# A change to a kernel

A Trainium2 kernel in raw Bass. Each change is traced through the code before it is run; then its result is given, and at the end why.

## The kernel

This version passes the check below. Parts that the changes do not touch are left out, as marked.

~~~python
import math
from contextlib import ExitStack
import concourse.bass as bass
from concourse import mybir
ALU = mybir.AluOpType
ACT = mybir.ActivationFunctionType
AX = mybir.AxisListType
F32 = mybir.dt.float32
F16 = mybir.dt.float16
I32 = mybir.dt.int32
P = 128
TC = 512
TPC = TC // P
EPS = 1e-5
HD = 16
UNITS = 4
GF = UNITS * HD
LAMBDA_INIT = 0.8 - 0.6 * math.exp(-0.3 * 11)
HALF = 64
Q_PARTS = (0, 0, 1)
K_PARTS = (0, 1, 0)
KR = HD * len(Q_PARTS)
KM = KR + 2
LIFT = 3
ONE = 2.0 ** 15
def diff_attention_moe(nc, x, Wq, Wk, Wv, Wo, lq1, lk1, lq2, lk2, gamma, beta, rn_g, rn_b,
                       router_w, router_b, ln_g, ln_b, w1, b1, w2, b2, out):
    NB, S, D = x.shape
    T = NB * S
    KD = D // P
    E, _, I = w1.shape
    IC = I // P
    G = D // HD // 2
    CH = S // TC
    KB = S // P
    NT = T // P
    NCH = T // TC
    assert D == 256 and S == 2048 and E == 8 and I == 1024 and KB == 16 and CH == 4
    qd = nc.dram_tensor("q_parts", (NB * G, 2, CH, HD * UNITS, TC), F16, kind="Internal").ap()
    kd = nc.dram_tensor("k_parts", (NB * G, 2, HD * UNITS, S), F16, kind="Internal").ap()
    md = nc.dram_tensor("max_rows", (2, 32, P), F16, kind="Internal").ap()
    od = nc.dram_tensor("attended", (NB * G, P, S), F32, kind="Internal").ap()
    x1d = nc.dram_tensor("x1", (T + P, D), F32, kind="Internal").ap()
    combd = nc.dram_tensor("expert_shares", (T * E, 1), F32, kind="Internal").ap()
    xhd = nc.dram_tensor("xh", (T, D), F32, kind="Internal").ap()
    lgd = nc.dram_tensor("logits", (P, NT, E), F32, kind="Internal").ap()
    TS = P
    USED = (2 * T + E * (TS - 1)) // TS
    NTL = USED + USED % 2
    with ExitStack() as top:
# ... lines 51 to 56 stand in the diff
        stage_join(nc, locals())
        W1 = top.enter_context(nc.sbuf_tensor("W1", [P, E, KD, I], F32))
        b1c = top.enter_context(nc.sbuf_tensor("b1c", [P, E, IC], F32))
        b2s = top.enter_context(nc.sbuf_tensor("b2s", [P, E, D], F32))
        owner_i = top.enter_context(nc.sbuf_tensor("owner_i", [P, NTL], I32))
        routes = top.enter_context(nc.sbuf_tensor("routes", [P, NTL, 3], I32))
        ln_cols = top.enter_context(nc.sbuf_tensor("ln_cols", [P, 2, E, KD], F32))
        stage_route(nc, locals())
        stage_experts(nc, locals())
    stage_finish(nc, locals())
def opener(nc, ctx):
    return (lambda n, s, d: ctx.enter_context(nc.sbuf_tensor(n, s, d)),
# ... lines 69 to 85 stand in the diff
        half_exp = sb("half_exp", [1, 2], I32)
        lean = sb("lean", [1, 2], I32)
        lifted = sb("lifted", [1, 2], I32)
        lift_bits = sb("lift_bits", [1, 2], I32)
        one_row = sb("one_row", [1, P], F32)
        lift = sb("lift", [P, 2], F32)
# ... lines 92 to 133 stand in the diff
            nc.gpsimd.memset(ident[:], 0.0).then_inc(zeroed, 1)
# ... lines 135 to 200 stand in the diff
                                    ).then_inc(lift_chain, 1)
            dve.wait_ge(lift_chain, 2)
            for m in range(2):
                nc.vector.tensor_tensor(lean[:, m:m + 1], half_exp[:, 1 - m:2 - m], half_exp[:, m:m + 1],
                                        ALU.subtract).then_inc(lift_chain, 1)
            dve.wait_ge(lift_chain, 4)
            nc.vector.tensor_scalar(lifted[:], lean[:], float(127 + LIFT), None, ALU.add).then_inc(lift_chain, 1)
            dve.wait_ge(lift_chain, 5)
# ... lines 209 to 215 stand in the diff
                    for h in range(2):
                        nc.vector.tensor_scalar(
# ... lines 218 to 230 stand in the diff
    RS = RC * KB
    LAG = 2
    AHEAD = KB + 6 + LAG
    CUT = 2 * KB - AHEAD
    RING = 4 * UNITS
    KC = S // TC
# ... lines 237 to 245 stand in the diff
        row_max = sb("row_max", [P, 16], F32)
        neg_max = sb("neg_max", [P, 16], F32)
        max_parts = sb("max_parts", [P, 2, 16], F16)
# ... lines 249 to 258 stand in the diff
        max_loaded = [sem(f"max_loaded{i}") for i in range(2)]
        att_stored = [sem(f"att_stored{i}") for i in range(2)]
        gate_pool, gate_dve = sem("gate_pool"), sem("gate_dve")
        ROWS = [(h, i) for i in range(len(Q_PARTS)) for h in range(2)]
        QKD = 16 * 2 * len(ROWS)
        MXD = 16 * 2
        FIRST = UNITS * LAG
        CT = UNITS * KB
        ring, spare = [0, 1, 2], 3
        tile_bank, tile_after, att_bank, att_after = {}, {}, [], []
        for lc in range(RC):
            att_bank.append(spare)
            for i in range(FIRST + CT * lc, FIRST + CT * (lc + 1)):
                tile_bank[i] = ring[(i - FIRST) % CT % 3]
            oldest = (CT - 2) % 3
            ring, spare = [ring[(oldest + 1) % 3], ring[(oldest + 2) % 3], spare], ring[oldest]
        assert ring == [0, 1, 2] and spare == 3
        for i in range(FIRST):
            tile_bank[i] = tile_bank[i + UNITS * RS]
        last = {}
        for i in range(UNITS * RS + FIRST):
            if i >= FIRST and (i - FIRST) % CT == 0:
                lc = (i - FIRST) // CT
                att_after.append(last[att_bank[lc]])
                last[att_bank[(lc - 1) % RC]] = "attended"
            tile_after[i] = last.get(tile_bank[i])
            last[tile_bank[i]] = i
        def at(h, i):
            return slice(HALF * h + HD * i, HALF * h + HD * (i + 1))
        block = ctx.enter_context(nc.Block())
        @block.sync
        def _(sp):
            for s in (pv_done, att_copied, *max_done, *max_loaded, *att_stored):
                sp.sem_inc(s, 1)
            q_rows = qd.rearrange("g s c (h d u) t -> g s h d c u t", h=2, d=HD)
            k_rows = kd.rearrange("g s (h d u) t -> g s h d u t", h=2, d=HD)
            def load_qk(p, g):
                for h, i in ROWS:
                    sp.dma_start(Q[p][at(h, i)].rearrange("d c u t -> d c (u t)"),
                                 q_rows.rearrange("g s h d c u t -> g s h d c (u t)")[g, Q_PARTS[i], h]
                                 ).then_inc(qk_loaded[p], 16)
                    sp.dma_start(K[p][at(h, i)].rearrange("d u t -> d (u t)"),
                                 k_rows.rearrange("g s h d u t -> g s h d (u t)")[g, K_PARTS[i], h]
                                 ).then_inc(qk_loaded[p], 16)
            def load_max(done, lc):
                p, c = lc // CH % 2, lc % CH
                sp.wait_ge(max_blocks_ready, done)
                sp.dma_start(md[lc % 2].rearrange("i (b q) -> b i q", q=32), max_blocks[lc % 2][:]
                             ).then_inc(max_rows_written, 16)
                sp.wait_ge(max_rows_written, 16 * done)
                for h in range(2):
# ... lines 310 to 323 stand in the diff
                    sp.wait_ge(att_copied, it * RC + lc + 2)
                    sp.dma_start(od.rearrange("(i p) r (c t) -> i p c r t", p=2, c=CH)[it, lc // CH, lc % CH],
                                 att[lc % 2][:]).then_inc(att_stored[lc % 2], 16)
                sp.wait_ge(pv_done, it * RS + 1)
                load_qk(1, it * 2 + 1)
                for lc in range(RC):
                    if lc > 0:
                        store_att(lc - 1)
                    if lc == CH:
                        load_qk(0, (it * 2 + 2) % (NB * G))
                    load_max(it * RC + lc + 2, lc + 1)
                store_att(RC - 1)
            for p in range(2):
                sp.wait_ge(att_stored[p], 16 * PAIRS * CH + 1)
                sp.wait_ge(max_loaded[p], MXD * (PAIRS * CH + (p == 0)) + 1)
# ... lines 339 to 357 stand in the diff
                pool.wait_ge(row_max_ready, done)
                if not first:
                    pool.wait_ge(max_blocks_ready, done - 1)
                pool.sem_inc(gate_pool, 1)
                nc.gpsimd.tensor_scalar(max_parts[:, 0, :], row_max[:], -1.0 / ONE, None, ALU.mult
                                        ).then_inc(high_ready, 1)
                nc.gpsimd.tensor_scalar(neg_max[:], row_max[:], -1.0 / ONE, None, ALU.mult
                                        ).then_inc(high_ready, 1)
                pool.wait_ge(high_ready, 2 * done)
                pool.sem_inc(gate_pool, 1)
                nc.gpsimd.tensor_tensor(max_parts[:, 1, :], neg_max[:], max_parts[:, 0, :], ALU.subtract
                                        ).then_inc(max_parts_ready, 1)
            cut_maxima(1, True)
            with pool.Fori(0, PAIRS) as it:
                for lc in range(RC):
                    if lc % CH == 0:
                        pool.wait_ge(pv_done, it * RS + lc * KB + 1)
                        pool.sem_inc(gate_pool, 1)
                        if lc == 0:
                            copy_v(1, it * 2 + 1)
                        else:
                            copy_v(0, (it * 2 + 2) % (NB * G))
                    cut_maxima(it * RC + lc + 2)
        @block.tensor
        def _(pe):
            def score_pair(item, lc, at_pair):
                p, c, b = lc // CH % 2, lc % CH, at_pair % 2
                up, t, kc = at_pair // 16, at_pair // KC % TPC, at_pair % KC
                pe.wait_ge(max_done[b], item + 1)
                for h in range(2):
                    r = slice(HALF * h, HALF * h + KR)
# ... lines 389 to 398 stand in the diff
                i = 4 * ls + u
                p, c, kb = ls % RS // (CH * KB), ls % RS // KB % CH, ls % KB
                if tile_after[i] == "attended":
                    pe.wait_ge(att_copied, attended + 1)
                elif tile_after[i] is not None:
                    pe.wait_ge(exp_done, base + tile_after[i] + 1)
                r = slice(HALF * (u % 2), HALF * (u % 2) + KM)
                nc.tensor.matmul(banks[tile_bank[i]][:], K[p][r, u // 2, kb * P:(kb + 1) * P],
                                 Q[p][r, c, u // 2, :], start=True, stop=True).then_inc(scoresT_ready, 1)
            pe.wait_ge(max_loaded[0], MXD + 1)
            for ls in range(LAG):
                for u in range(UNITS):
                    scores_of(0, ls, u)
            with pe.Fori(0, PAIRS) as it:
                for lc in range(RC):
                    for kb in range(KB):
                        j = lc * KB + kb
                        ahead = (j + AHEAD) % RS
                        item = it * RS + j + AHEAD
                        if ahead == CH * KB:
                            pe.wait_ge(qk_loaded[1], QKD * (it + 1))
                        if ahead == 0:
                            pe.wait_ge(qk_loaded[0], QKD * (it + 1))
                        if kb == KB - LAG:
                            pe.wait_ge(max_loaded[(lc + 1) % 2], MXD * (it * CH + (lc + 1) // 2 + 1) + 1)
                        def weigh(s, part):
                            wp, wk = s // KB // CH, s % KB
                            if part == 0:
                                if wk == 0:
                                    pe.wait_ge(exp_done, it * 4 * RS + att_after[s // KB] + 1)
                                else:
                                    pe.wait_ge(exp_done, it * 4 * RS + 4 * s + 4)
                                if s % (CH * KB) == 0:
                                    pe.wait_ge(v_copied, 2 * it + wp + 1)
                            for u in range(UNITS):
                                q = slice(TC // 2 * part, TC // 2 * (part + 1))
                                mm = nc.tensor.matmul(banks[att_bank[s // KB]][32 * u:32 * u + 32, q], V[wp][:, wk, u // 2, :],
                                                      probs[:, 4 * s % RING + u, q],
                                                      start=(wk == 0 and part == 0), stop=(wk == KB - 1), skip_group_check=True)
                            if part == 1:
                                mm.then_inc(pv_done, 1)
                        weigh(j, 0)
                        score_pair(item, ahead // KB, ahead % KB * 2)
# ... lines 442 to 444 left out
                        score_pair(item, ahead // KB, ahead % KB * 2 + 1)
# ... lines 446 to 448 left out
        def _(act):
            def exps(base, ls):
                for u in range(UNITS):
                    i = 4 * ls + u
                    act.wait_ge(scoresT_ready, base + i + 1)
                    nc.scalar.activation(probs[:, i % RING, :], banks[tile_bank[i]][:], ACT.Exp,
                                         scale=SCALE).then_inc(exp_done, 1)
            def copy_att(it, lc):
                act.wait_ge(pv_done, it * RS + (lc + 1) * KB + 1)
                act.wait_ge(att_stored[lc % 2], 16 * (it * CH + lc // 2) + 1)
                nc.scalar.copy(att[lc % 2][:], banks[att_bank[lc]][:]).then_inc(att_copied, 1)
            for ls in range(LAG):
                exps(0, ls)
            with act.Fori(0, PAIRS) as it:
                for j in range(RS):
                    act.wait_ge(pv_done, it * RS + max(j, 1))
                    exps(it * 4 * RS, j + LAG)
                    if j % KB == KB - 1:
                        copy_att(it, j // KB)
        @block.vector
        def _(dve):
            def maxima(item, lc, i, between=None):
                for b in range(2):
# ... lines 472 to 475 left out
                    nc.vector.tensor_reduce(half_max[lc % 2][:, :, up, t, kc], scores[:, b], AX.X, ALU.max
                                            ).then_inc(max_done[b], 1)
            def take_maxima(items, lc):
                dve.wait_ge(max_done[1], items + 1)
                dve.sem_inc(gate_dve, 1)
                nc.vector.tensor_reduce(row_max[:], half_max[lc % 2][:].rearrange("p h u t k -> p (h u t) k"),
                                        AX.X, ALU.max).then_inc(row_max_ready, 1)
            def turn_maxima(done, lc, loaded):
                dve.wait_ge(max_parts_ready, done)
                dve.wait_ge(max_loaded[lc % 2], loaded + 1)
                dve.sem_inc(gate_dve, 1)
                nc.vector.transpose(max_blocks[lc % 2][:], max_parts[:].rearrange("p s i -> p (s i)")
                                    ).then_inc(max_blocks_ready, 1)
            for i in range(AHEAD):
                between = None
                if i == KB:
                    between = lambda: take_maxima(KB, 0)
                if i == KB + 1:
                    between = lambda: turn_maxima(1, 0, 0)
                maxima(i, i // KB, i % KB, between)
            with dve.Fori(0, PAIRS) as it:
                for lc in range(RC):
                    for kb in range(KB):
                        ahead = (lc * KB + kb + AHEAD) % RS
                        item = it * RS + lc * KB + kb + AHEAD
                        between = None
                        if kb == CUT:
                            between = lambda: take_maxima(it * RS + (lc + 2) * KB, lc + 1)
                        if kb == CUT + 1:
                            between = lambda: turn_maxima(it * RC + lc + 2, lc + 1, MXD * (it * CH + (lc + 1) // 2))
                        maxima(item, ahead // KB, ahead % KB, between)
class Chain:
    def __init__(self, eng, sem, base=0):
        self.eng, self.sem, self.base, self.n = eng, sem, base, 0
    def add(self, ins):
        ins.then_inc(self.sem, 1)
        self.n += 1
    def wait(self):
        self.eng.wait_ge(self.sem, self.base + self.n)
def stage_join(nc, a):
    x, Wo, od, x1d, xhd, lgd = (a[n] for n in ("x", "Wo", "od", "x1d", "xhd", "lgd"))
    lams = [a[n] for n in ("lq1", "lk1", "lq2", "lk2")]
    gamma, beta, rn_g, rn_b, router_w, router_b = (a[n] for n in ("gamma", "beta", "rn_g", "rn_b", "router_w", "router_b"))
    NB, CH, KD, G, D, E, S, ident = (a[n] for n in ("NB", "CH", "KD", "G", "D", "E", "S", "ident"))
    NU = G * UNITS
    TPC = 8
    TC = TPC * P
    CH = a["S"] // TC
    NL = 4 + 1 + 3 + 4
    with ExitStack() as ctx:
        sb, ps, sem = opener(nc, ctx)
        wo = sb("wo", [P, KD, D], F32)
        lam_in = sb("lam_in", [P, 4, HD], F32)
        lam_mul = sb("lam_mul", [P, 2, HD], F32)
# ... lines 530 to 544 left out
        heads = sb("heads", [P, G, TC], F32)
        rcp = sb("rcp", [P, TPC, NU], F32)
        rcc = sb("rcc", [P, TPC, NU], F32)
        scaled = sb("scaled", [P, 2, NU, HD], F32)
# ... lines 549 to 554 left out
        xhT = sb("join_xhT", [P, KD, TC], F32)
# ... lines 556 to 570 left out
        (consts_loaded, setup_chain, coef_ones, lam_summed, lam_exped, rw_scaled, rw_turned, rw_ready,
         in_loaded, x_used, turned, scaled_ready, att_ready, att_turned, attT_ready, y_ready, z_ready,
         zs_ready, ln_chain, x1_ready, xh_ready, xh_turned, xhT_ready, logits_ready, lgs_ready,
         out_stored) = (sem("j_" + n) for n in names)
        W2, w2, w2_loaded = a["W2"], a["w2"], sem("j_w2_loaded")
        half_set, j_gate_pool, j_gate_dve = sem("j_half_set"), sem("j_gate_pool"), sem("j_gate_dve")
        var_ready, ve_ready, rs_ready = ([sem(f"j_{n}{i}") for i in range(3)] for n in ("var", "ve", "rs"))
        NC = NB * CH
        block = ctx.enter_context(nc.Block())
        @block.sync
        def _(sp):
            for s in (turned, x_used, scaled_ready, zs_ready, att_ready, attT_ready, z_ready,
                      lgs_ready, xhT_ready, out_stored, logits_ready):
                sp.sem_inc(s, 1)
            def row(v, n, parts=P):
                return v.rearrange("(o d) -> o d", o=1).to_broadcast((parts, n))
# ... lines 587 to 591 left out
            consts += [(lam_in[:, i, :], row(l, HD)) for i, l in enumerate(lams)]
            assert len(consts) == NL
            for dst, src in consts:
                sp.dma_start(dst, src).then_inc(consts_loaded, 16)
            def load_chunk(n):
                b, c = n // CH, n % CH
                sp.dma_start(heads[:], od.rearrange("(b g) p (c t) -> b c p g t", b=NB, c=CH)[b, c]
# ... lines 599 to 604 left out
            with sp.Fori(0, NB) as b:
                with sp.Fori(0, CH) as c:
                    n = b * CH + c
                    sp.wait_ge(turned, TPC * (n + 1) + 1)
                    sp.wait_ge(x_used, TPC * (n + 1) + 1)
                    load_chunk((n + 1) % NC)
                    sp.wait_ge(x1_ready, TPC * (n + 1))
                    sp.dma_start(x1d[0:NB * S].rearrange("(p b c j) d -> b c p j d", b=NB, j=TPC, p=P)[b, c], x1[:]
                                 ).then_inc(out_stored, 16)
                    sp.wait_ge(xh_ready, TPC * (n + 1))
                    sp.dma_start(xhd.rearrange("(p b c j) d -> b c p j d", b=NB, j=TPC, p=P)[b, c], xh[:]
                                 ).then_inc(out_stored, 16)
                    sp.wait_ge(lgs_ready, TPC * (n + 1) + 1)
                    sp.dma_start(lgd.rearrange("p (b c j) e -> b c p j e", b=NB, c=CH)[b, c], lgs[:]
                                 ).then_inc(out_stored, 16)
            sp.wait_ge(out_stored, 48 * NC + 1)
            sp.wait_ge(in_loaded, 32 * (NC + 1))
            sp.wait_ge(w2_loaded, 16 * E)
        @block.gpsimd
        def _(pool):
# ... lines 625 to 628 left out
            with pool.Fori(0, NC) as n:
# ... lines 630 to 633 left out
                for j in range(TPC):
                    pool.wait_ge(scaled_ready, TPC * n + j + 2)
                    s = scaled[:, j % 2].rearrange("p (h c) d -> p h c d", c=2)
                    nc.gpsimd.tensor_tensor(att[:, j, :].rearrange("p (h d) -> p h d", d=HD), s[:, :, 0, :],
                                            s[:, :, 1, :], ALU.add).then_inc(att_ready, 1)
                def rsqrt(i, tiles):
                    pool.wait_ge(var_ready[i], TPC * n + tiles.stop)
                    pool.sem_inc(j_gate_pool, 1)
                    nc.gpsimd.tensor_scalar(ve[i][:, tiles.start:tiles.stop], mv[i][:, tiles.start:tiles.stop, 1],
                                            EPS, None, ALU.add).then_inc(ve_ready[i], 1)
                    pool.wait_ge(ve_ready[i], TPC // len(tiles) * n + tiles.stop // len(tiles))
                    nc.gpsimd.tensor_tensor(rs[i][:, tiles.start:tiles.stop], ve[i][:, tiles.start:tiles.stop],
                                            minus_half[:, tiles.start:tiles.stop], ALU.pow).then_inc(rs_ready[i], 1)
# ... lines 647 to 649 left out
        def _(act):
            act.wait_ge(lam_summed, 1)
            nc.scalar.activation(lam_exp[:], lam_sum[:], ACT.Exp).then_inc(lam_exped, 1)
            with act.Fori(0, NC) as n:
                for j in range(TPC):
                    act.wait_ge(att_turned, TPC * n + j + 1)
                    nc.scalar.copy(attT[:, j, :], turn[j % 2][:, 0:D]).then_inc(attT_ready, 1)
# ... lines 657 to 663 left out
        def _(pe):
            pe.wait_ge(rw_scaled, 1)
            for k in range(KD):
                mm = nc.tensor.transpose(turn[0][:, k * E:(k + 1) * E], rw_rows[:, k * P:(k + 1) * P], ident[0:E, 0:E])
            mm.then_inc(rw_turned, 1)
            pe.wait_ge(rw_ready, 1)
            with pe.Fori(0, NC) as n:
                pe.wait_ge(in_loaded, 32 * (n + 1))
                for j in range(TPC):
                    pe.wait_ge(scaled_ready, TPC * n + max(j - 1, 0) + 1)
                    for g in range(G):
                        mm = nc.tensor.transpose(token_major[j % 2][:, g * UNITS:(g + 1) * UNITS, :],
                                                 heads[:, g, j * P:(j + 1) * P], ident[:])
                    mm.then_inc(turned, 1)
                pe.wait_ge(xhT_ready, TPC * n + 1)
                pe.wait_ge(lgs_ready, TPC * n + 1)
                def turn_att(j):
                    pe.wait_ge(att_ready, TPC * n + j + 2)
                    pe.wait_ge(attT_ready, TPC * n + max(j - 1, 0) + 1)
                    for k in range(KD):
                        mm = nc.tensor.transpose(turn[j % 2][:, k * P:(k + 1) * P], att[:, j, k * P:(k + 1) * P],
                                                 ident[:])
                    mm.then_inc(att_turned, 1)
                def turn_xh(j):
                    pe.wait_ge(xh_ready, TPC * n + j + 1)
                    pe.wait_ge(xhT_ready, TPC * n + max(j - 1, 0) + 1)
                    for k in range(KD):
                        mm = nc.tensor.transpose(turn[j % 2][:, k * P:(k + 1) * P], xh[:, j, k * P:(k + 1) * P],
                                                 ident[:])
                    mm.then_inc(xh_turned, 1)
                turn_att(0)
                for j in range(TPC):
# ... lines 696 to 700 left out
                    for k in range(KD):
                        mm = nc.tensor.matmul(product(j), attT[:, j, k * P:(k + 1) * P], wo[:, k, :],
                                              start=(k == 0), stop=(k == KD - 1), skip_group_check=True)
                    mm.then_inc(y_ready, 1)
                pe.wait_ge(z_ready, TPC * (n + 1) + 1)
                turn_xh(0)
                for j in range(TPC):
# ... lines 708 to 712 left out
                    for k in range(KD):
                        mm = nc.tensor.matmul(product(j)[:, 0:E], xhT[:, k, j * P:(j + 1) * P], rw_T[:, k, :],
                                              start=(k == 0), stop=(k == KD - 1), skip_group_check=True)
                    mm.then_inc(logits_ready, 1)
        @block.vector
        def _(dve):
# ... lines 719 to 722 left out
            nc.vector.tensor_reduce(lam_sum[:], lam_mul[:], AX.X, ALU.add).then_inc(lam_summed, 1)
# ... lines 724 to 741 left out
            with dve.Fori(0, NC) as n:
                chain = Chain(dve, ln_chain, n * LINKS)
                def layernorm(i, src, dst, done, before, tiles=range(TPC)):
# ... lines 745 to 748 left out
                    dve.sem_inc(j_gate_dve, 1)
                    for j in tiles:
                        nc.vector.bn_aggr(mv[i][:, j, :], st[i][:, j, :]).then_inc(var_ready[i], 1)
                    dve.wait_ge(var_ready[i], TPC * n + tiles[-1] + 1)
                    dve.wait_ge(rs_ready[i], TPC // len(tiles) * n + tiles.stop // len(tiles))
                    for j in tiles:
                        nc.vector.tensor_scalar(dst[:, j, :], src(j), mv[i][:, j, 0:1], rs[i][:, j:j + 1],
                                                ALU.subtract, ALU.mult).then_inc(done, 1)
# ... lines 757 to 767 left out
                for pair in (range(j, j + 2) for j in range(0, TPC, 2)):
# ... lines 769 to 772 left out
                    dve.sem_inc(j_gate_dve, 1)
# ... lines 774 to 792 left out
def stage_route(nc, a):
    lgd, ln_g, ln_b, b1, b2, owner_i, routes, ln_cols, b1c, b2s, combd = (
        a[n] for n in ("lgd", "ln_g", "ln_b", "b1", "b2", "owner_i", "routes", "ln_cols", "b1c", "b2s", "combd"))
    NT, KD, IC, E, T, TS, NTL, D, ident = (a[n] for n in ("NT", "KD", "IC", "E", "T", "TS", "NTL", "D", "ident"))
    W1, w1 = a["W1"], a["w1"]
    TM = T // TS
    with ExitStack() as ctx:
        sb, ps, sem = opener(nc, ctx)
# ... lines 801 to 816 left out
        both = sb("both", [P, NT, E], F32)
# ... lines 818 to 821 left out
        tiles = sb("tiles", [P, E], F32)
        ends = [sb(f"ends{i}", [P, E], F32) for i in range(2)]
        base = sb("base", [P, E], F32)
# ... lines 825 to 856 left out
        (loaded, rows_loaded, ones_set, upper_set, consts_set, chain_sem, gap_ready, eg_ready,
         both_ready, counted_ready, turned_ready, hot_ready, coded_ready,
         comb_ready, comb_stored, w1_loaded, b2_loaded) = (sem("r_" + n) for n in names)
# ... lines 860 to 877 left out
        def _(pool):
            nc.gpsimd.memset(ones[:], 1.0).then_inc(ones_set, 1)
            pool.wait_ge(ones_set, 1)
# ... lines 881 to 898 left out
        def _(pe):
# ... lines 900 to 907 left out
            for r in range(2):
                for t in range(NT):
                    pe.wait_ge(hot_ready, 2 * (r * NT + t + 1))
                    mm = nc.tensor.matmul(coded[:, 0:NTL], row_hot[:, r, t, :], tile_hot[:, r, t, :],
                                          start=(r == 0 and t == 0), stop=(r == 1 and t == NT - 1))
            mm.then_inc(coded_ready, 1)
# ... lines 914 to 1004 left out
def stage_experts(nc, a):
    xhd, x1d, combd, W1, W2, b1c, b2s, owner_i, routes, ln_cols = (
        a[n] for n in ("xhd", "x1d", "combd", "W1", "W2", "b1c", "b2s", "owner_i", "routes", "ln_cols"))
    KD, IC, D, E, I, USED, ident = (a[n] for n in ("KD", "IC", "D", "E", "I", "USED", "ident"))
# ... lines 1009 to 1011 left out
    with ExitStack() as ctx:
        sb, ps, sem = opener(nc, ctx)
# ... lines 1014 to 1022 left out
        pxT = ps("e_xT", [P, TC], F32)
        pre = ps("pre", [P, IC, P], F32)
        py = [ps(f"py{i}", [P, TC], F32) for i in range(2)]
        names = ("cur_ready", "gate", "turned", "xgT_ready", "pre_ready", "u_ready", "h_ready", "py_ready", "y_ready",
                 "ys_ready", "added", "w1_ready")
        (cur_ready, gate, turned, xgT_ready, pre_ready, u_ready, h_ready, py_ready, y_ready,
         ys_ready, added, w1_ready) = (sem("e_" + n) for n in names)
        xg_loaded = [sem(f"e_xg_loaded{i}") for i in range(XB)]
        part_loaded = [sem(f"e_part_loaded{i}") for i in range(XB)]
# ... lines 1032 to 1044 left out
        def _(sp):
            for s in (y_ready, ys_ready):
                sp.sem_inc(s, 2)
            sp.wait_ge(added, 16 * USED)
        @block.gpsimd
        def _(pool):
            def take_routes(n, i, tiles=XB):
                nc.gpsimd.tensor_copy(cur[i][:, 0:tiles, :], routes[:, bass.ds(n, tiles), :]).then_inc(cur_ready, 1)
# ... lines 1053 to 1060 left out
            def step(n, it, q, left):
                if left >= FAR:
# ... lines 1063 to 1067 left out
                    pool.sem_inc(gate, 1)
# ... lines 1069 to 1072 left out
                pool.sem_inc(gate, 1)
# ... lines 1074 to 1079 left out
            pool.sem_inc(gate, 1)
# ... lines 1081 to 1084 left out
        def _(pe):
            def turn_rows(n, it, q):
                pe.wait_ge(xg_loaded[q], 16 * (it + 1))
                for k in range(KD):
                    mm = nc.tensor.transpose(pxT[:, k * P:(k + 1) * P], xg[q][:, k * P:(k + 1) * P], ident[:])
                mm.then_inc(turned, 1)
            def times_w1(n, p):
                pe.wait_ge(w1_ready, n + 1)
                pe.wait_ge(xgT_ready, KD * (n + 1))
                for c in range(IC):
                    for k in range(KD):
                        mm = nc.tensor.matmul(pre[:, c, :], w1[p][:, k, c * P:(c + 1) * P],
                                              xgT[p][:, k * P:(k + 1) * P], start=(k == 0), stop=(k == KD - 1))
                mm.then_inc(pre_ready, 1)
            def step(n, it, q, left):
# ... lines 1100 to 1108 left out
                for c in range(IC):
                    mm = nc.tensor.matmul(py[p][:, 0:D], h[p][:, c, :],
                                          W2[:, bass.ds(e, 1), c, :], start=(c == 0), stop=(c == IC - 1))
                mm.then_inc(py_ready, 1)
# ... lines 1113 to 1175 left out
def stage_finish(nc, a):
    x1d, out, NT, T, D = (a[n] for n in ("x1d", "out", "NT", "T", "D"))
    FT = TPC
    NC = NT // FT
    with ExitStack() as ctx:
        sb, ps, sem = opener(nc, ctx)
# ... lines 1182 to 1186 left out
        half_set, st_ready, var_ready, ve_ready, rs_ready, fin_ready, gate_pool, gate_dve = (
            sem("f_" + n) for n in ("half_set", "st_ready", "var_ready", "ve_ready", "rs_ready", "fin_ready",
                                    "gate_pool", "gate_dve"))
        z_loaded = [sem(f"f_z_loaded{n}") for n in range(NC)]
        stored = sem("f_stored")
        block = ctx.enter_context(nc.Block())
        @block.sync
        def _(sp):
            for n in range(NC):
                sp.dma_start(z[:, n], x1d[0:T].rearrange("(p n j) d -> n p j d", p=P, n=NC)[n]).then_inc(z_loaded[n], 16)
            for n in range(NC):
                sp.wait_ge(fin_ready, FT * (n + 1))
                sp.dma_start(out.rearrange("b (c j p) d -> (b c) p j d", j=FT, p=P)[n], fin[:, n]).then_inc(stored, 16)
            sp.wait_ge(stored, 16 * NC)
        @block.gpsimd
        def _(pool):
            nc.gpsimd.memset(minus_half[:], -0.5).then_inc(half_set, 1)
            pool.wait_ge(half_set, 1)
            for n in range(NC):
                pool.wait_ge(var_ready, FT * (n + 1))
                pool.sem_inc(gate_pool, 1)
# ... lines 1208 to 1211 left out
        def _(dve):
            def moments(n):
# ... lines 1214 to 1217 left out
                dve.sem_inc(gate_dve, 1)
# ... lines 1219 to 1251 left out
~~~

## The check

Each version is built for the chip and then run in the instruction-level simulator with its race detector on. The run must end, and the outputs must be finite and agree with the reference within bounds. A version can fail by a data race, a semaphore race, a deadlock, NaN or inf, wrong values, a read of memory that it has not written, or a refusal by the build. The simulator fills memory that was never written with NaN and refuses most reads of bytes that still belong to an earlier tile.

## Change 1, to the kernel above

~~~diff
--- before.py
+++ after.py
@@ -51,6 +51,9 @@
         ident = top.enter_context(nc.sbuf_tensor("ident", [P, P], F32))
         with ExitStack() as held:
             values = held.enter_context(nc.sbuf_tensor("values", [P, NB * G, KB, 2 * HD], F32))
+            Q = [held.enter_context(nc.sbuf_tensor(f"Q{i}", [P, CH, 2, TC], F16)) for i in range(2)]
+            K = [held.enter_context(nc.sbuf_tensor(f"K{i}", [P, 2, S], F16)) for i in range(2)]
+            V = [held.enter_context(nc.sbuf_tensor(f"V{i}", [P, KB, 2, 32], F32)) for i in range(2)]
             stage_project(nc, locals())
             stage_attend(nc, locals())
         W2 = top.enter_context(nc.sbuf_tensor("W2", [P, E, IC, D], F32))
@@ -69,17 +72,19 @@
             lambda n, s, d: ctx.enter_context(nc.psum_tensor(n, s, d)),
             lambda n: ctx.enter_context(nc.semaphore(n)))
 def stage_project(nc, a):
-    x, Wq, Wk, Wv, qd, kd, values = (a[n] for n in ("x", "Wq", "Wk", "Wv", "qd", "kd", "values"))
+    x, Wq, Wk, Wv, qd, kd, values, Q, K, V = (a[n] for n in ("x", "Wq", "Wk", "Wv", "qd", "kd", "values", "Q", "K", "V"))
     NB, CH, KD, G, D, ident = (a[n] for n in ("NB", "CH", "KD", "G", "D", "ident"))
     MC = 2 * D // P
     ITEMS = 2 * MC
+    NC = NB * CH
+    TURN_AT = ITEMS // 2
     with ExitStack() as ctx:
         sb, ps, sem = opener(nc, ctx)
         wraw = sb("wraw", [P, KD, 2, 2 * D], F32)
         wqk = sb("wqk", [P, KD, 2, 2 * D], F32)
         wv = sb("wv", [P, KD, D], F32)
         xs = sb("xs", [P, TPC, D], F32)
-        xT = sb("xT", [P, KD, TC], F32)
+        xT = [sb(f"xT{i}", [P, KD, TC], F32) for i in range(2)]
         parts = sb("parts", [P, 4, 2, TC], F16)
         w_peak = sb("w_peak", [P, 2], F32)
         peak = sb("peak", [1, 2], F32)
@@ -92,42 +97,61 @@
         pxT = [ps(f"pxT{i}", [P, TC], F32) for i in range(KD)]
         pj = [ps(f"pj{i}", [P, TC], F32) for i in range(4)]
         pv = [ps(f"pv{i}", [P, 2, D], F32) for i in range(2)]
-        names = ("w_loaded", "zeroed", "ident_ready", "row_set", "wqk_ready", "x_loaded",
+        names = ("wqk_loaded", "wv_loaded", "zeroed", "ident_ready", "row_set", "wqk_ready", "x_loaded",
                  "x_turned", "xT_ready", "proj_ready", "hi_ready", "lo_ready", "v_ready", "values_ready",
-                 "w_peaked", "peaks_turned", "lift_chain", "lift_bits_ready", "lift_spread", "lift_ready")
-        (w_loaded, zeroed, ident_ready, row_set, wqk_ready, x_loaded, x_turned, xT_ready,
+                 "w_peaked", "peaks_turned", "lift_chain", "lift_bits_ready", "lift_spread", "lift_ready",
+                 "ones_set", "v_zeroed", "v_ones_set", "group_loaded")
+        (wqk_loaded, wv_loaded, zeroed, ident_ready, row_set, wqk_ready, x_loaded, x_turned, xT_ready,
          proj_ready, hi_ready, lo_ready, v_ready, values_ready, w_peaked, peaks_turned, lift_chain,
-         lift_bits_ready, lift_spread, lift_ready) = (sem(n) for n in names)
+         lift_bits_ready, lift_spread, lift_ready, ones_set, v_zeroed, v_ones_set, group_loaded) = (sem(n) for n in names)
         parts_stored = [sem(f"parts_stored{i}") for i in range(4)]
+        ROWS = [(h, i) for i in range(len(Q_PARTS)) for h in range(2)]
         block = ctx.enter_context(nc.Block())
         @block.sync
         def _(sp):
-            for s in (x_turned, xT_ready, v_ready, values_ready, lo_ready, *parts_stored):
-                sp.sem_inc(s, 1)
-            sp.dma_start(wraw[:, :, 0, :], Wq.rearrange("(k p) f -> p k f", p=P)).then_inc(w_loaded, 16)
-            sp.dma_start(wraw[:, :, 1, :], Wk.rearrange("(k p) f -> p k f", p=P)).then_inc(w_loaded, 16)
-            sp.dma_start(wv[:], Wv.rearrange("(k p) f -> p k f", p=P)).then_inc(w_loaded, 16)
             def load_x(n):
                 sp.dma_start(xs[:], x.rearrange("b (c j p) d -> (b c) p j d", j=TPC, p=P)[n]).then_inc(x_loaded, 16)
+            def load_first_group():
+                for s in range(4):
+                    sp.wait_ge(parts_stored[s], 32 * CH * (ITEMS // 4))
+                sp.wait_ge(ones_set, 4)
+                q_rows = qd.rearrange("g s c (h d u) t -> g s h d c u t", h=2, d=HD)
+                k_rows = kd.rearrange("g s (h d u) t -> g s h d u t", h=2, d=HD)
+                for h, i in ROWS:
+                    r = slice(HALF * h + HD * i, HALF * h + HD * (i + 1))
+                    sp.dma_start(Q[0][r].rearrange("d c u t -> d c (u t)"),
+                                 q_rows.rearrange("g s h d c u t -> g s h d c (u t)")[0, Q_PARTS[i], h]
+                                 ).then_inc(group_loaded, 16)
+                    sp.dma_start(K[0][r].rearrange("d u t -> d (u t)"),
+                                 k_rows.rearrange("g s h d u t -> g s h d (u t)")[0, K_PARTS[i], h]
+                                 ).then_inc(group_loaded, 16)
+            sp.dma_start(wraw[:, :, 0, :], Wq.rearrange("(k p) f -> p k f", p=P)).then_inc(wqk_loaded, 16)
+            sp.dma_start(wraw[:, :, 1, :], Wk.rearrange("(k p) f -> p k f", p=P)).then_inc(wqk_loaded, 16)
             load_x(0)
-            with sp.Fori(0, NB) as b:
-                with sp.Fori(0, CH) as c:
-                    n = b * CH + c
-                    sp.wait_ge(x_turned, n + 2)
-                    load_x((n + 1) % (NB * CH))
-                    for i in range(ITEMS):
-                        sp.wait_ge(lo_ready, n * ITEMS + i + 2)
-                        if i < MC:
-                            dst = qd.rearrange("(b g) s c r t -> b c g r s t", b=NB)
-                        else:
-                            dst = kd.rearrange("(b g) s r (c t) -> b c g r s t", b=NB, c=CH)
-                        for h in range(2):
-                            g = 2 * (i % MC) + h
-                            sp.dma_start(
-                                dst[b, c, g], parts[64 * h:64 * h + 64, i % 4, :, :]).then_inc(parts_stored[i % 4], 16)
+            sp.dma_start(wv[:], Wv.rearrange("(k p) f -> p k f", p=P)).then_inc(wv_loaded, 16)
+            for n in range(NC):
+                b, c = n // CH, n % CH
+                if n == 0:
+                    sp.wait_ge(x_turned, 1)
+                    load_x(1)
+                for i in range(ITEMS):
+                    if i == TURN_AT and n + 2 < NC:
+                        sp.wait_ge(x_turned, n + 2)
+                        load_x(n + 2)
+                    if i == TURN_AT and n == CH:
+                        load_first_group()
+                    sp.wait_ge(lo_ready, n * ITEMS + i + 1)
+                    if i < MC:
+                        dst = qd.rearrange("(b g) s c r t -> b c g r s t", b=NB)
+                    else:
+                        dst = kd.rearrange("(b g) s r (c t) -> b c g r s t", b=NB, c=CH)
+                    for h in range(2):
+                        g = 2 * (i % MC) + h
+                        sp.dma_start(
+                            dst[b, c, g], parts[64 * h:64 * h + 64, i % 4, :, :]).then_inc(parts_stored[i % 4], 16)
             for stored in parts_stored:
-                sp.wait_ge(stored, 32 * NB * CH * (ITEMS // 4) + 1)
-            sp.wait_ge(x_loaded, 16 * (NB * CH + 1))
+                sp.wait_ge(stored, 32 * NC * (ITEMS // 4))
+            sp.wait_ge(group_loaded, 16 * 2 * len(ROWS))
         @block.gpsimd
         def _(pool):
             nc.gpsimd.memset(one_row[:], 1.0).then_inc(row_set, 1)
@@ -135,66 +159,100 @@
             pool.wait_ge(zeroed, 1)
             nc.gpsimd.affine_select(out=ident[:], in_=ident[:], compare_op=ALU.not_equal, fill=1.0, base=0,
                                     pattern=[[-1, P]], channel_multiplier=1).then_inc(ident_ready, 1)
+            pool.wait_ge(ident_ready, 1)
+            for i in range(2):
+                for h in range(2):
+                    nc.gpsimd.memset(K[i][HALF * h + 32:HALF * h + 64], ONE).then_inc(ones_set, 1)
+            pool.wait_ge(ones_set, 4)
+            for i in range(2):
+                nc.gpsimd.memset(V[i][:], 0.0).then_inc(v_zeroed, 1)
+            pool.wait_ge(v_zeroed, 2)
+            for i in range(2):
+                nc.gpsimd.memset(V[i][:, :, :, HD:HD + 1], 1.0).then_inc(v_ones_set, 1)
         @block.scalar
         def _(act):
-            with act.Fori(0, NB) as b:
-                with act.Fori(0, CH) as c:
-                    n = b * CH + c
-                    act.wait_ge(x_turned, n + 2)
-                    act.wait_ge(v_ready, 2 * n + 1)
-                    for k in range(KD):
-                        nc.scalar.copy(xT[:, k, :], pxT[k][:]).then_inc(xT_ready, 1)
-                    for i in range(ITEMS):
-                        act.wait_ge(proj_ready, n * ITEMS + i + 1)
-                        act.wait_ge(parts_stored[i % 4], 32 * (n * (ITEMS // 4) + i // 4) + 1)
-                        nc.scalar.copy(parts[:, i % 4, 0, :], pj[i % 4][:]).then_inc(hi_ready, 1)
-                    for j in range(TPC):
-                        act.wait_ge(v_ready, 2 * n + j // 2 + 2)
-                        nc.scalar.copy(values[:, bass.ds(b * G, G), bass.ds(c * TPC + j, 1), :]
-                                       .rearrange("p g o f -> p g (o f)"),
-                                       pv[j // 2][:, j % 2, :].rearrange("p (g f) -> p g f", g=G)
-                                       ).then_inc(values_ready, 1)
+            def copy_xT(n):
+                act.wait_ge(x_turned, n + 1)
+                if n >= 2:
+                    act.wait_ge(proj_ready, ITEMS * (n - 1))
+                    act.wait_ge(v_ready, 2 * (n - 1))
+                for k in range(KD):
+                    nc.scalar.copy(xT[n % 2][:, k, :], pxT[k][:]).then_inc(xT_ready, 1)
+            def copy_values(n):
+                b, c = n // CH, n % CH
+                for j in range(TPC):
+                    act.wait_ge(v_ready, 2 * n + j // 2 + 1)
+                    nc.scalar.copy(values[:, b * G:(b + 1) * G, c * TPC + j, :],
+                                   pv[j // 2][:, j % 2, :].rearrange("p (g f) -> p g f", g=G)
+                                   ).then_inc(values_ready, 1)
+            copy_xT(0)
+            copy_values(0)
+            for n in range(NC):
+                for i in range(ITEMS):
+                    if i == TURN_AT and n + 1 < NC:
+                        copy_xT(n + 1)
+                    act.wait_ge(proj_ready, n * ITEMS + i + 1)
+                    done = n * (ITEMS // 4) + i // 4
+                    if done > 0:
+                        act.wait_ge(parts_stored[i % 4], 32 * done)
+                    nc.scalar.copy(parts[:, i % 4, 0, :], pj[i % 4][:]).then_inc(hi_ready, 1)
+                if n >= 1:
+                    copy_values(n)
         @block.tensor
         def _(pe):
-            pe.wait_ge(ident_ready, 1)
-            pe.wait_ge(w_peaked, 2)
-            for m in range(2):
-                mm = nc.tensor.transpose(pv[0][0:1, 0, m * P:(m + 1) * P], w_peak[:, m:m + 1], ident[:])
-            mm.then_inc(peaks_turned, 1)
-            pe.wait_ge(lift_bits_ready, 1)
-            pe.wait_ge(row_set, 1)
-            nc.tensor.matmul(pv[1][:, 0, 0:2], one_row[:], lift_bits[:].bitcast(F32), start=True, stop=True
-                             ).then_inc(lift_spread, 1)
-            pe.wait_ge(wqk_ready, 4 * KD)
-            with pe.Fori(0, NB * CH) as n:
+            def turn_x(n):
                 pe.wait_ge(x_loaded, 16 * (n + 1))
-                pe.wait_ge(xT_ready, KD * n + 1)
+                if n >= 1:
+                    pe.wait_ge(xT_ready, KD * n)
                 for k in range(KD):
                     for j in range(TPC):
                         mm = nc.tensor.transpose(pxT[k][:, j * P:(j + 1) * P], xs[:, j, k * P:(k + 1) * P], ident[:])
                 mm.then_inc(x_turned, 1)
-                pe.wait_ge(xT_ready, KD * (n + 1) + 1)
-                for i in range(ITEMS):
-                    pe.wait_ge(lo_ready, n * ITEMS + max(i - 3, 0) + 1)
+            def times_wv(n, tiles):
+                for j in tiles:
+                    if n >= 1 and j % 2 == 0:
+                        pe.wait_ge(values_ready, TPC * (n - 1) + j + 2)
                     for k in range(KD):
-                        mm = nc.tensor.matmul(pj[i % 4][:], wqk[:, k, i // MC, (i % MC) * P:(i % MC + 1) * P],
-                                              xT[:, k, :], start=(k == 0), stop=(k == KD - 1))
-                    mm.then_inc(proj_ready, 1)
-                pe.wait_ge(values_ready, TPC * n + 1)
-                for j in range(TPC):
-                    for k in range(KD):
-                        mm = nc.tensor.matmul(pv[j // 2][:, j % 2, :], xT[:, k, j * P:(j + 1) * P], wv[:, k, :],
+                        mm = nc.tensor.matmul(pv[j // 2][:, j % 2, :], xT[n % 2][:, k, j * P:(j + 1) * P], wv[:, k, :],
                                               start=(k == 0), stop=(k == KD - 1), skip_group_check=True)
                     if j % 2 == 1:
                         mm.then_inc(v_ready, 1)
+            pe.wait_ge(ident_ready, 1)
+            turn_x(0)
+            pe.wait_ge(w_peaked, 2)
+            for m in range(2):
+                mm = nc.tensor.transpose(pj[2][0:1, m * P:(m + 1) * P], w_peak[:, m:m + 1], ident[:])
+            mm.then_inc(peaks_turned, 1)
+            pe.wait_ge(wv_loaded, 16)
+            pe.wait_ge(xT_ready, KD)
+            times_wv(0, range(1))
+            pe.wait_ge(lift_bits_ready, 1)
+            pe.wait_ge(row_set, 1)
+            nc.tensor.matmul(pj[3][:, 0:2], one_row[:], lift_bits[:].bitcast(F32), start=True, stop=True
+                             ).then_inc(lift_spread, 1)
+            times_wv(0, range(1, TPC))
+            pe.wait_ge(wqk_ready, 4 * KD)
+            for n in range(NC):
+                pe.wait_ge(xT_ready, KD * (n + 1))
+                for i in range(ITEMS):
+                    if i == TURN_AT and n + 1 < NC:
+                        turn_x(n + 1)
+                    if n * ITEMS + i >= 4:
+                        pe.wait_ge(lo_ready, n * ITEMS + i - 3)
+                    for k in range(KD):
+                        mm = nc.tensor.matmul(pj[i % 4][:], wqk[:, k, i // MC, (i % MC) * P:(i % MC + 1) * P],
+                                              xT[n % 2][:, k, :], start=(k == 0), stop=(k == KD - 1))
+                    mm.then_inc(proj_ready, 1)
+                if n >= 1:
+                    times_wv(n, range(TPC))
         @block.vector
         def _(dve):
-            dve.wait_ge(w_loaded, 48)
+            dve.wait_ge(wqk_loaded, 32)
             for m in range(2):
                 nc.vector.tensor_reduce(w_peak[:, m:m + 1], wraw[:, :, m, :], AX.XY, ALU.max,
                                         apply_absolute_value=True).then_inc(w_peaked, 1)
             dve.wait_ge(peaks_turned, 1)
-            nc.vector.tensor_reduce(peak[:], pv[0][0:1, 0, :].rearrange("o (m p) -> o m p", m=2), AX.X, ALU.max
+            nc.vector.tensor_reduce(peak[:], pj[2][0:1, 0:2 * P].rearrange("o (m p) -> o m p", m=2), AX.X, ALU.max
                                     ).then_inc(lift_chain, 1)
             dve.wait_ge(lift_chain, 1)
             nc.vector.tensor_scalar(half_exp[:], peak[:].bitcast(I32), 24, None, ALU.logical_shift_right
@@ -209,7 +267,7 @@
             nc.vector.tensor_scalar(lift_bits[:], lifted[:], 23, None, ALU.logical_shift_left
                                     ).then_inc(lift_bits_ready, 1)
             dve.wait_ge(lift_spread, 1)
-            nc.vector.tensor_copy(lift[:], pv[1][:, 0, 0:2]).then_inc(lift_ready, 1)
+            nc.vector.tensor_copy(lift[:], pj[3][:, 0:2]).then_inc(lift_ready, 1)
             dve.wait_ge(lift_ready, 1)
             for k in range(KD):
                 for m in range(2):
@@ -218,13 +276,13 @@
                             wqk[:, k, m, :].rearrange("p (g h d u) -> p h g d u", h=2, d=HD, u=2)[:, h],
                             wraw[:, k, m, :].rearrange("p (g u h d) -> p h g d u", h=2, d=HD, u=2)[:, h],
                             lift[:, m:m + 1], None, ALU.mult).then_inc(wqk_ready, 1)
-            with dve.Fori(0, NB * CH) as n:
+            for n in range(NC):
                 for i in range(ITEMS):
                     dve.wait_ge(hi_ready, n * ITEMS + i + 1)
                     nc.vector.tensor_tensor(parts[:, i % 4, 1, :], pj[i % 4][:], parts[:, i % 4, 0, :],
                                             ALU.subtract).then_inc(lo_ready, 1)
 def stage_attend(nc, a):
-    qd, kd, md, od, values = (a[n] for n in ("qd", "kd", "md", "od", "values"))
+    qd, kd, md, od, values, Q, K, V = (a[n] for n in ("qd", "kd", "md", "od", "values", "Q", "K", "V"))
     NB, CH, G, KB, S = (a[n] for n in ("NB", "CH", "G", "KB", "S"))
     PAIRS = NB * G // 2
     RC = 2 * CH
@@ -237,9 +295,6 @@
     SCALE = HD ** -0.5 * 2.0 ** (-2 * LIFT)
     with ExitStack() as ctx:
         sb, ps, sem = opener(nc, ctx)
-        Q = [sb(f"Q{i}", [P, CH, 2, TC], F16) for i in range(2)]
-        K = [sb(f"K{i}", [P, 2, S], F16) for i in range(2)]
-        V = [sb(f"V{i}", [P, KB, 2, 32], F32) for i in range(2)]
         probs = sb("probs", [P, RING, TC], F32)
         att = [sb(f"att{i}", [P, TC], F32) for i in range(2)]
         half_max = [sb(f"half_max{i}", [P, 2, 2, TPC, KC], F32) for i in range(2)]
@@ -249,10 +304,10 @@
         max_blocks = [sb(f"max_blocks{i}", [P, 32], F16) for i in range(2)]
         scores = ps("scores", [P, 2, 2, TC], F32)
         banks = [ps(f"bank{i}", [P, TC], F32) for i in range(4)]
-        names = ("ones_set", "v_preset", "row_max_ready", "high_ready", "max_parts_ready", "max_blocks_ready", "max_rows_written",
-                 "scoresT_ready", "exp_done", "pv_done", "att_copied", "v_copied", "first_loaded", "rest_loaded")
-        (ones_set, v_preset, row_max_ready, high_ready, max_parts_ready, max_blocks_ready, max_rows_written,
-         scoresT_ready, exp_done, pv_done, att_copied, v_copied, first_loaded, rest_loaded) = (sem(n) for n in names)
+        names = ("row_max_ready", "high_ready", "max_parts_ready", "max_blocks_ready", "max_rows_written",
+                 "scoresT_ready", "exp_done", "pv_done", "att_copied", "v_copied")
+        (row_max_ready, high_ready, max_parts_ready, max_blocks_ready, max_rows_written,
+         scoresT_ready, exp_done, pv_done, att_copied, v_copied) = (sem(n) for n in names)
         scores_ready = [sem(f"scores_ready{i}") for i in range(2)]
         max_done = [sem(f"max_done{i}") for i in range(2)]
         qk_loaded = [sem(f"qk_loaded{i}") for i in range(2)]
@@ -310,14 +365,6 @@
                     sp.dma_start(Q[p][HALF * h + KR:HALF * h + KM, c, :, :].rearrange("s u t -> s (u t)"),
                                  md[lc % 2].rearrange("(s h i) q -> h s (i q)", s=2, h=2)[h]
                                  ).then_inc(max_loaded[lc % 2], 16)
-            sp.wait_ge(ones_set, 4)
-            for h, i in ROWS:
-                sp.dma_start(Q[0][at(h, i), 0, 0], q_rows[0, Q_PARTS[i], h, :, 0, 0]).then_inc(first_loaded, 16)
-                sp.dma_start(K[0][at(h, i), 0], k_rows[0, K_PARTS[i], h, :, 0]).then_inc(first_loaded, 16)
-            for h, i in ROWS:
-                sp.dma_start(Q[0][at(h, i), 0, 1], q_rows[0, Q_PARTS[i], h, :, 0, 1]).then_inc(rest_loaded, 16)
-                sp.dma_start(K[0][at(h, i), 1], k_rows[0, K_PARTS[i], h, :, 1]).then_inc(rest_loaded, 16)
-                sp.dma_start(Q[0][at(h, i), 1:], q_rows[0, Q_PARTS[i], h, :, 1:]).then_inc(rest_loaded, 16)
             load_max(1, 0)
             with sp.Fori(0, PAIRS) as it:
                 def store_att(lc):
@@ -339,19 +386,9 @@
             sp.wait_ge(qk_loaded[0], QKD * PAIRS)
         @block.gpsimd
         def _(pool):
-            for i in range(2):
-                for h in range(2):
-                    nc.gpsimd.memset(K[i][HALF * h + 32:HALF * h + 64], ONE).then_inc(ones_set, 1)
-            pool.wait_ge(ones_set, 4)
-            for i in range(2):
-                nc.gpsimd.memset(V[i][:], 0.0).then_inc(v_preset, 1)
-            pool.wait_ge(v_preset, 2)
-            for i in range(2):
-                nc.gpsimd.memset(V[i][:, :, :, HD:HD + 1], 1.0).then_inc(v_preset, 1)
             def copy_v(p, g):
                 nc.gpsimd.tensor_copy(V[p][:, :, :, 0:HD], values[:, bass.ds(g, 1), :, :]
                                       .rearrange("p o k (h d) -> p (o k) h d", h=2)).then_inc(v_copied, 1)
-            pool.wait_ge(v_preset, 4)
             nc.gpsimd.tensor_copy(V[0][:, :, :, 0:HD], values[:, 0, :, :].rearrange("p k (h d) -> p k h d", h=2)
                                   ).then_inc(v_copied, 1)
             def cut_maxima(done, first=False):
@@ -389,10 +426,7 @@
                     mm = nc.tensor.matmul(scores[:, b, h, :], Q[p][r, c, up, t * P:(t + 1) * P],
                                           K[p][r, up, kc * TC:(kc + 1) * TC], start=True, stop=True)
                 mm.then_inc(scores_ready[b], 1)
-            pe.wait_ge(first_loaded, QKD)
             for i in range(AHEAD):
-                if i == KB // 2:
-                    pe.wait_ge(rest_loaded, QKD * 3 // 2)
                 for b in range(2):
                     score_pair(i, i // KB, i % KB * 2 + b)
             def scores_of(base, ls, u, attended=None):
~~~

### Trace

1. The hunks, in order.
- `Q`, `K`, `V` move to `held`, alive across both stages.
- `stage_project`: `NC`, `TURN_AT = 4`; `xT` becomes two buffers.
- `w_loaded` splits into `wqk_loaded` and `wv_loaded`. New: `ones_set`, `v_zeroed`, `v_ones_set`, `group_loaded`. The `sem_inc` presets go. The SP loop is unrolled and gains `load_first_group`.
- Pool: memsets of `K` and `V` move in.
- ACT: `copy_xT`, `copy_values`. PE: `turn_x`, `times_wv`; peaks go to `pj[2]`, lift to `pj[3]`.
- DVE: reads `pj[2]` and `pj[3]`; loop unrolled.
- `stage_attend`: allocations, first loads, memsets and their waits removed.

Constants: KD=2, MC=4, ITEMS=8, TPC=4, G=8, CH=4. NB is not printed. `load_first_group` needs n==4, so NB≥2; with NB=1 the final `group_loaded` wait would never be met.

2. `xs` and `x_loaded`. `turn_x(n)` waits `16*(n+1)` and raises `x_turned` to n+1. `load_x(1)` follows `x_turned>=1`. `load_x(n+2)` follows `x_turned>=n+2`, which is `turn_x(n+1)` complete. Only one load is ever in flight, so each count has one meaning. The last load is `NC-1`, at n=NC-2, and `turn_x(NC-1)` consumes it. `wv` has its own semaphore, waited at 16; `wqk_loaded` is waited at the full 32.

3. `pxT`. `turn_x(n)` waits `xT_ready >= 2n`, so `copy_xT(n-1)` has read both banks. `copy_xT(n)` waits `x_turned >= n+1`. Both directions are ordered.

4. `xT[n%2]`. `copy_xT(2)` overwrites `xT[0]` after `proj_ready>=8` (chunk 0 projections) and `v_ready>=2` (`times_wv(0)`). `copy_xT(3)` needs 16 and 4. `times_wv(1)` gives 4 at the end of PE chunk 1, after `values_ready>=2` and `>=4`, which the early `copy_values(0)` supplies. Readers wait `xT_ready >= 2(n+1)` at the top of chunk n, and for n >= 1 `times_wv(n)` comes later in that chunk; `times_wv(0)` runs before the loop, after its own wait for `xT_ready >= 2`.

5. Is there a cycle at TURN_AT? Chunk 0, i=4:
- PE `turn_x(1)` needs `x_loaded` 32, from SP's `load_x(1)`, issued before any `lo_ready` wait.
- ACT has copied items 0–3 before `copy_xT(1)`, which needs `x_turned>=2`.
- SP stores items 0–3, then waits `x_turned>=2`.
- PE item 4 waits `lo_ready>=1`; ACT item 4 waits `parts_stored[0]>=32`, from SP item 0.

Chunk 1, i=4: `turn_x(2)` needs `load_x(2)`, issued at SP chunk 0, i=4. `copy_xT(2)` needs 8 and 2, both passed. No cycle forms, and the last chunk skips both calls.

6. `pv`. With j=0, `times_wv(n)` waits `4(n-1)+2`, the two copies out of `pv[0]`. With j=2 it waits `4(n-1)+4`, covering `pv[1]`. `copy_values(n)` waits `2n+1` for j=0,1 and `2n+2` for j=2,3. PE writes `pv[1]` while ACT reads `pv[0]`, a different bank. In `pv[0]`, group j=0 is finished before j=1's `start=True` clears the bits, so its data stay. The lift matmul between the two goes to `pj[3]`, another bank.

7. Start-up use of `pj[2]` and `pj[3]`. The transposes write `pj[2][0:1, 0:256]`, within 512 columns, and DVE reads it after `peaks_turned`. The lift matmul writes `pj[3][:,0:2]`, read after `lift_spread`. The first projections into these banks follow `wqk_ready>=8`. That follows `lift_ready` and the `lift_chain` waits, so both DVE reads are complete. ACT's early `copy_values(0)` needs `v_ready` 2, reached after `lift_bits_ready`. Of ACT that chain needs only `copy_xT(0)`, which stands before `copy_values(0)`, so ACT blocks nothing it depends on.

8. `pj` and `parts`. Item m≥4 waits `lo_ready>=m-3`, so DVE has finished item m-4 on the same bank; ACT's read of it came earlier through `hi_ready`. ACT overwrites slot `i%4` after `parts_stored>=32*done`. DVE's write of the low half follows `hi_ready`, which follows that wait. SP waits `lo_ready>=m+1`.

9. Can the counts on `parts_stored[s]` be met ambiguously? For ACT's wait `32*done`, the next pair on that slot depends on ACT's own copy, so the wait is exact.

The new wait in `load_first_group` is `32*4*2 = 256` per slot, at n=4, i=4. It is placed after SP has already issued items 0–3 of chunk 4. Each slot then has 8 finished pairs from batch 0 (256) and a ninth pair in flight, heading for 288. Can those increments fill the 256?
- The ninth pair on slot s follows `lo_ready>=33+s`.
- That follows `hi_ready`, and so ACT's copy.
- ACT's copy followed `parts_stored[s]>=32*8=256`.

So 256 was reached by the first eight pairs alone before the ninth was issued, and SP is ordered after that through `lo_ready`. The wait is met by a single set of increments and closes.

10. DRAM reads in `load_first_group`. Index 0 of `qd` and `kd` is batch 0, group 0, written in chunks 0–3 (items 0 and 4), all within the 256. The stores in flight go to b=1, rows 8 and up. The loads do not overlap them.

11. Destinations. `r` covers rows 0–47 and 64–111 of `Q[0]` and `K[0]`. The memset of `K` covers 32–63 and 96–127, overlapping at 32–47 and 96–111; `sp.wait_ge(ones_set, 4)` puts the DMA after it. Rows 48–49 keep ONE for the KM read. The access patterns equal those of `load_qk(0, 0)`. Twelve DMAs give 192, which the end of the block waits for in full.

12. Pool. `V` is zeroed, `v_zeroed>=2` is waited, then column 16 is set. `v_ones_set` is never waited on, so these memsets are the last Pool instructions and are closed only by the end of the block. The next stage's copy writes columns 0–15, which are disjoint. PE's first read of `V` follows `v_copied`.

13. Removed waits: `ones_set`, `v_preset`, `first_loaded`, `rest_loaded`. Their work now rests on the block boundary. `values`, `qd` and `ident` cross that same boundary with `values_ready`'s last increments unwaited, so the boundary carries engine writes. DMA completion is waited explicitly by SP. `load_max(1, 0)` writes `Q` rows 48–49, which the group load does not touch. `first_loaded` and `rest_loaded` have no remaining printed use; lines 389–398 stand in the diff and both uses are gone.

14. Space. `stage_project` per partition: `wraw` 8 KiB, `wqk` 8, `wv` 2, `xs` 4, `xT` 8, `parts` 8, so 38 KiB. New: `Q` 16, `K` 16, `V` 8, so 40 KiB. `values` is 16 KiB × NB. `stage_attend` holds the same `Q`, `K`, `V` plus `probs` 32 KiB and `half_max`, `att`, a total close to this stage's. The total cannot be closed without NB; it would take NB near 8 to approach the limit. PSUM stays at 2+4+2 = 8 banks. Semaphores grow by five in this stage and shrink by four in the next.

15. Weighing. No count disagrees, no cycle appears, and every overwritten buffer has a wait on its last reader. The riskiest new spot is the `parts_stored[s]>=256` wait with a later pair in flight. ACT's `act.wait_ge(parts_stored[i % 4], 32 * done)` closes it, carried to SP through `hi_ready` and `lo_ready`. Next in risk are the unwaited `V` memsets at the block end and the unprinted NB. The version is expected to pass.

Verdict before the run: it passes the check (chance of passing: 77 in 100).

### Result

The version passed the check. It also gave the right result on a Trainium2 chip.

## Why change 1 passed

A near version failed with a data race:

~~~text
RaceCondition: Serialization hazard (Pool instruction with Q7 core 2 writing SBUF partitions 32-47 then Pool instruction with Q7 core 0 writing SBUF partitions 32-47): the earlier instruction is Pool instruction #8 and engine Pool is only synchronized with Pool instructions through #6 when the current instruction issues; two Q7 cores both reading, or both writing, the same 16 SBUF partitions at the same time can corrupt data and hang the Pool engine (seen on trn2 hardware). Make the Pool engine wait for the earlier instruction's completion before it issues the current one.
Earlier instruction:
[cut]
~~~

From that version to this one:

~~~diff
--- before.py
+++ after.py
@@ -160,7 +160,9 @@
             nc.gpsimd.affine_select(out=ident[:], in_=ident[:], compare_op=ALU.not_equal, fill=1.0, base=0,
                                     pattern=[[-1, P]], channel_multiplier=1).then_inc(ident_ready, 1)
+            pool.wait_ge(ident_ready, 1)
             for i in range(2):
                 for h in range(2):
                     nc.gpsimd.memset(K[i][HALF * h + 32:HALF * h + 64], ONE).then_inc(ones_set, 1)
+            pool.wait_ge(ones_set, 4)
             for i in range(2):
                 nc.gpsimd.memset(V[i][:], 0.0).then_inc(v_zeroed, 1)
~~~

The weakest place was the Pool queue of `stage_project`, where the memsets of `K` and `V` now follow `affine_select` on `ident`. The rule comes from the message: two Q7 cores must not both read, or both write, the same 16 SBUF partitions at once. It holds across different tensors. Cores count from the operand's start partition. `K[i][HALF * h + 32:HALF * h + 64]` with h=0 starts at 32, so core 0 writes 32-47. An instruction on `ident[:]` or `V[i][:]` starts at 0, so core 2 writes 32-47. The Trainium skill's GPSIMD Engine Reference adds that consecutive Pool instructions are no barrier between cores.

The near version's message names core 2 first, then core 0. The earlier instruction is cut from the message, but the printed Pool block leaves one pair: the memset of `ident` is already waited for through `zeroed` and the `V` memsets come later, so the pair is `affine_select` followed by the first `K` memset. `pool.wait_ge(ident_ready, 1)` closes that pair.

`pool.wait_ge(ones_set, 4)` closes the reverse pair, `K` memsets then `V` memsets; a version lacking only that line is not run. In the earlier kernel this same wait stood before the `V` memsets, and the `K` memsets opened the Pool stream of `stage_attend`, with no full-width instruction before them in that block.

The cross-engine counts also hold. The wait for 256 on `parts_stored[s]` is met by eight pairs alone, since ACT waited for 256 before the ninth pair could issue.

The trace in hindsight. Step 2 has one false number: `load_x(n + 2)` under `n + 2 < NC` issues the last load, `NC-1`, at n=NC-3, not at n=NC-2; the ordering argument of that step is unaffected. The trace missed the risk that the near run exposes: steps 11 and 12 never examine the Pool neighbours `affine_select` and the `K` memsets, and neither `pool.wait_ge(ident_ready, 1)` nor `pool.wait_ge(ones_set, 4)` is credited. Step 9 decided the forecast, and its 256 and 288 recount correctly, as do the 192 of step 11 and the 38 and 40 KiB of step 14. Steps 12 and 13 rested on the block boundary, whose behaviour is not printed; steps 1 and 14 rested on the unprinted NB. The result settles those doubts: NB is at least 2, the space fits, and the unwaited `v_ones_set` memsets raise no race.

To carry over. When Pool instructions are moved beside others, compare the start partitions of each pair, adjacent or not: where they differ, the partitions overlap and both instructions read, or both write, them, look for a completion wait or an explicit drain between them, even when the tensors are different.
